# A change to a kernel

A Trainium2 kernel in raw Bass. Each change is traced through the code before it is run; then its result is given, and at the end why.

## The inputs

From the reference program:

~~~python
kernel_name = 'mk_adj_resnorm_d4_adj_r2_2fde83'
~~~

The reference program's inputs, by name, type and shape:

~~~text
x: float32 [16, 512, 128]
adj: float32 [512, 512]
L0_gnn_weight: float32 [128, 128]
L0_gnn_bias: float32 [128]
L1_gnn_w3_w: float32 [128, 256]
L1_gnn_w3_b: float32 [128]
L1_gnn_u3_w: float32 [128, 128]
L1_gnn_u3_b: float32 [128]
L1_gnn_w4_w: float32 [128, 256]
L1_gnn_w4_b: float32 [128]
L1_gnn_w5_w: float32 [128, 256]
L1_gnn_w5_b: float32 [128]
L1_gnn_u5_w: float32 [128, 128]
L1_gnn_u5_b: float32 [128]
L2_gnn_W: float32 [128, 128]
L2_gnn_b: float32 [128]
L3_gnn_W: float32 [2, 128, 128]
L3_gnn_e: float32 [1, 128]
L3_gnn_bias: float32 [128]
~~~

## The kernel

This version passes the check below. Parts that the changes do not touch are left out, as marked.

~~~python
from contextlib import ExitStack
import concourse.bass as bass
from concourse import mybir
P = 128
B, N, D = 16, 512, 128
T = N // P
STEPS = 5
EPS_NORM, EPS_LN = 1e-12, 1e-5
NEG = -9000000000000000.0
LOWEST = -3.0e38
COUNT_CAP = 200.0
F32 = mybir.dt.float32
F32R = mybir.dt.float32r
BF16 = mybir.dt.bfloat16
I32 = mybir.dt.int32
ALU = mybir.AluOpType
ACT = mybir.ActivationFunctionType
L0, L2, L3 = 0, STEPS + 1, STEPS + 2
UNITS = B * (STEPS + 3)
LAST = B * STEPS
BLOCK = 32
BLOCKS = P // BLOCK
AFTER = B * (STEPS + 1)
SWAPPED = [*range(B, LAST), *range(AFTER, AFTER + B)]
LAGS = {"turn": (0, 0, 0, 0), "add": (2, 1, None, None), "stats": (2, 1, 1, 1), "norm": (4, 3, 2, 2), "split": (5, 4, 12, None),
        "cross": (5, None, 10, None), "back": (6, None, 13, None)}
RING = 8
LAST_PROMPT = 10
IN_STEP = 10
SLOTS = UNITS + 1 + LAGS["norm"][3] + 1
def stage(u):
    return u // B
def is_step(u):
    return B <= u < AFTER
def is_inner(u):
    return B <= u < LAST
def turn_lag(u):
    if stage(u) == L0:
        return 2
    if not is_step(u):
        return 1
    k = u - LAST
    return 4 + k // 4 if k <= IN_STEP else k - 5
def lag(what, u):
    if what == "add" and B - 2 <= u < B:
        return 1
    if stage(u) == L0 and what in ("stats", "norm", "split", "cross", "back"):
        return LAGS[what][0] + max(0, u - LAST_PROMPT)
    return LAGS[what][0 if stage(u) == L0 else 1 if is_step(u) else stage(u) - L2 + 2]
NORMED = sorted((u for u in range(UNITS) if not is_inner(u)), key=lambda u: (u + turn_lag(u), -u))
ADDED = [*range(B - 3), B - 2, B - 3, B - 1]
SPLIT = sorted((u for u in NORMED if stage(u) != L3), key=lambda u: u + turn_lag(u) + lag("split", u))
def norms_at(s, what):
    return [u for u in NORMED if lag(what, u) is not None and u + turn_lag(u) + lag(what, u) == s]
def by_dve(n):
    return T // 2 if n <= LAST_PROMPT or is_step(n) and n - LAST >= IN_STEP - 2 else 0
SHARED = [u for u in NORMED if by_dve(u)]
HALVES = (slice(0, T // 2), slice(T // 2, T))
ADJ_AT = 9
BEFORE_AT = 2
OWNER_AT = 4
WEIGHTS_AT = 13
CHOSEN_AT = [B + 10 + 3 * k for k in range(T)]
LATE_AT = [at + 2 for at in CHOSEN_AT]
VALUE_AT = [at + 2 for at in CHOSEN_AT]
SUM_AT = VALUE_AT[-1] + 4
WHOLE_AT = SUM_AT + T + 1
L2_AT = WHOLE_AT + T + 3
assert L2_AT + T <= 4 * B
DIAG_AT = LAST
DIAG_EXP_AT = AFTER + 3
EXP_AT = AFTER + 5
INV_AT = EXP_AT + T
MIX_AT = EXP_AT + T + 1
assert MIX_AT + T <= UNITS - B
DOWN_AT = 1 + LAGS["cross"][2]
OUT_AT = 1 + LAGS["norm"][3]
def turns_at(s):
    found = []
    if s == ADJ_AT:
        found.append(("adj", 0))
    if MIX_AT <= s < MIX_AT + T:
        found.append(("mix", s - MIX_AT))
    found += [("back", u) for u in norms_at(s, "cross") if stage(u) == L0]
    if s == BEFORE_AT:
        found.append(("before", 0))
    if s == OWNER_AT:
        found.append(("owner", 0))
    if WEIGHTS_AT <= s < WEIGHTS_AT + 2:
        found.append(("weights", s - WEIGHTS_AT))
    if s in CHOSEN_AT:
        found.append(("chosen", CHOSEN_AT.index(s)))
    if s in VALUE_AT:
        found.append(("value", VALUE_AT.index(s)))
    found += [("result", u) for u in norms_at(s, "turn") if is_step(u)]
    return found
TURNS = [x for s in range(SLOTS) for x in turns_at(s)]
TURN_NO = {x: i for i, x in enumerate(TURNS)}
SWAP_LAG = 6
Z_BEHIND = 0
def swaps(u):
    return sum(v <= u and v % 2 == u % 2 for v in SWAPPED)
def swap_lag(u):
    return 3 if is_step(u) else DOWN_AT
def read_by_act(turn):
    return turn[0] == "back"
def reads(k):
    return sum(read_by_act(x) == read_by_act(TURNS[k]) for x in TURNS[:k + 1])
def nth(order, u):
    return order.index(u) + 1
def flat(v):
    return v.rearrange("p a n -> p (a n)")
def graph_layers(nc, x, adj, w0, b0, w3, b3, u3, ub3, w4, b4, w5, b5, u5, ub5, w2, b2, wl3, e, bl3, mix_dram, d_dram, swap_dram, out):
    with ExitStack() as ctx:
        def sb(name, shape, dt=F32):
            return ctx.enter_context(nc.sbuf_tensor(name, shape, dt))
        def sem(name):
            return ctx.enter_context(nc.semaphore(name))
        def bank(name):
            return ctx.enter_context(nc.psum_tensor(name, [P, N], F32))
        res = sb("res", [P, B, T, D])
        nat_hi = sb("nat_hi", [P, B, T, D], F32R)
        nat_lo = sb("nat_lo", [P, B, T, D], F32R)
        feat = sb("feat", [P, B, N])
        adj_hi = sb("adj_hi", [P, T, N], F32R)
        adj_lo = sb("adj_lo", [P, T, N], F32R)
        with nc.sbuf_tensor("mix", [P, T, N], F32) as mix:
            pass
        eye_hi = sb("eye_hi", [P, T, N], F32R)
        with nc.sbuf_tensor("chosen", [P, T, N], F32R) as chosen:
            pass
        with ExitStack() as again:
            _, d_cols = (again.enter_context(nc.sbuf_tensor(n, [P, w], F32)) for n, w in (("above_d_cols", (T - 1) * N), ("d_cols", N)))
        eye_lo = sb("eye_lo", [P, T, N], F32R)
        later = sb("later", [P, T, N])
        with nc.sbuf_tensor("rows", [P, T, N], F32) as rows:
            pass
        with nc.sbuf_tensor("share_rows", [P, 2, N], F32) as share_rows:
            pass
        feat_hi, feat_lo, reset_hi, reset_lo = (sb(n, [P, N], F32R) for n in ("feat_hi", "feat_lo", "reset_hi", "reset_lo"))
        agg_hi = sb("agg_hi", [P, 2, N], F32R)
        with nc.sbuf_tensor("agg_all", [P, 2, N], F32) as agg_all:
            pass
        agg_lo = sb("agg_lo", [P, 2, N], F32R)
        gate_r = sb("gate_r", [P, 2, N])
        gate_z = sb("gate_z", [P, 2, N])
        cand = sb("cand", [P, 2, N])
        W_R, W_ZR, W_H, U_GATE, U_CAND = range(5)
        w_hi = sb("w_hi", [P, 5, D], F32R)
        w_lo = sb("w_lo", [P, 5, D], F32R)
        W_L0, W_L2, W_L3, W_SELF = range(4)
        with ExitStack() as again:
            _, owner_hi, owner_lo = (again.enter_context(nc.sbuf_tensor(n, [P, w * P], t))
# ... lines 154 to 159 left out
        ident = sb("ident", [P, P])
        ones = sb("ones", [P, P])
        B_R, B_Z, B_H = range(3)
# ... lines 163 to 174 left out
        SHARE_DIAG, SHARE_REST = range(2)
        shares = sb("shares", [P, 2, T])
        before, upto = (gate_r[:, 1, i:i + 1] for i in range(2))
# ... lines 178 to 194 left out
        turn_ps = [bank(f"turn_ps{i}") for i in range(2)]
# ... lines 196 to 218 left out
        x_hi_made, x_lo_made = sem("x_hi_made"), sem("x_lo_made")
        agg_done, agg_hi_made, agg_lo_made = sem("agg_done"), sem("agg_hi_made"), sem("agg_lo_made")
        gate_done = sem("gate_done")
        z_done, cand_done = sem("z_done"), sem("cand_done")
        feat_hi_made, feat_lo_made = sem("feat_hi_made"), sem("feat_lo_made")
        r_made = sem("r_made")
        reset_made, reset_hi_made, reset_lo_made = sem("reset_made"), sem("reset_hi_made"), sem("reset_lo_made")
        z_made, cand_made = sem("z_made"), sem("cand_made")
        diff_made, move_made, state_made = sem("diff_made"), sem("move_made"), sem("state_made")
        turned = sem("turned")
        weighed = sem("weighed")
        swapped, swap_hi_made, swap_lo_made = sem("swapped"), sem("swap_hi_made"), sem("swap_lo_made")
        swap_out, swap_in = ([sem(f"{n}{i}") for i in range(2)] for n in ("swap_out", "swap_in"))
        turn_read, turn_read_act, rows_read = sem("turn_read"), sem("turn_read_act"), sem("rows_read")
        squared, length_made, shift_made = sem("squared"), sem("length_made"), sem("shift_made")
        seeded, bias_seeded, bits_set = sem("seeded"), sem("bias_seeded"), sem("bits_set")
        half_done, eps_added, last_normed = sem("half_done"), sem("eps_added"), sem("last_normed")
        mean_negated = sem("mean_negated")
        statted, aggregated = sem("statted"), sem("aggregated")
        rstd_made = sem("rstd_made")
        normed, normed_act = sem("normed"), sem("normed_act")
        split_hi_made, split_lo_made = sem("split_hi_made"), sem("split_lo_made")
        l2_hi_made, mix_hi_made = sem("l2_hi_made"), sem("mix_hi_made")
        def sums(n):
            return res[:, n % B, :, :] if n < AFTER else layer_ps[n % 4][:, :].rearrange("p (t d) -> p t d", t=T)
        def last_sums():
            one, two = layer_ps[(UNITS - 1) % 4], agg_ps[UNITS % 2]
            return [ps[:, :].rearrange("p (t d) -> p t d", t=T)[:, part, :] for ps, part in zip((one, two), HALVES)]
        def wait_normed(eng, u):
            if by_dve(u):
                eng.wait_ge(normed, nth(SHARED, u))
            if by_dve(u) < T:
                eng.wait_ge(normed_act, nth(NORMED, u))
        block = ctx.enter_context(nc.Block())
        @block.sync
        def _(sp):
            def col(v):
                return v.rearrange("(d o) -> d o", o=1)
            def row(v):
                return v.rearrange("(o d) -> o d", o=1)
            def load_x(b):
                sp.dma_start(res[:, b, :, :], x[b].rearrange("(p t) d -> p t d", t=T)).then_inc(x_in[b], 16)
            for t in range(T):
                if t == T // 2:
# ... lines 263 to 279 left out
            sp.dma_start(e_last[:, :], e[0:1, P - 1:P].to_broadcast([P, 1])).then_inc(param_in, 16)
            for b in range(5, B):
                load_x(b)
            sp.wait_ge(eye_lo_made, T)
            sp.dma_start(adj_hi[:, :, :].bitcast(F32), eye_hi[:, :, :].bitcast(F32)).then_inc(adj_copied, 16)
            sp.dma_start(adj_lo[:, :, :].bitcast(F32), eye_lo[:, :, :].bitcast(F32)).then_inc(adj_copied, 16)
            cells = mix_dram.rearrange("n m -> (n m)")[0:N * N:N + 1].rearrange("(p t) -> p t", t=T)
            def swap(u):
                sp.wait_ge(swapped, nth(SWAPPED, u))
                sp.dma_start(swap_dram[u % B], cand[:, u % 2, :]).then_inc(swap_out[u % 2], 16)
            def swap_back(u):
                sp.wait_ge(swap_out[u % 2], 16 * swaps(u))
                if swaps(u) > 1:
                    sp.wait_ge(swap_in[u % 2], 16 * BLOCKS * (swaps(u) - 1))
                if u >= AFTER:
                    sp.wait_ge(turn_read, reads(TURN_NO["result", u - B]))
                blocks = swap_dram[u % B].rearrange("(a i) (k q d) -> a q i k d", a=BLOCKS, q=BLOCKS, k=T)
                for j in range(BLOCKS):
                    part = slice(j * BLOCK, (j + 1) * BLOCK)
                    if u < AFTER:
                        to = nat_lo[part, u % B, :, :].rearrange("i k (a d) -> i k a d", a=BLOCKS).bitcast(F32)
                        sp.dma_start(to, blocks[:, j].rearrange("a i k d -> i k a d")).then_inc(swap_in[u % 2], 16)
                    else:
                        to = feat[part, u % B, :].rearrange("d (k q i) -> d k q i", k=T, q=BLOCKS)
                        rows_of = swap_dram[u % B].rearrange("(q d) (k a i) -> a d k q i", q=BLOCKS, k=T, a=BLOCKS)
                        sp.dma_start(to, rows_of[j]).then_inc(swap_in[u % 2], 16)
            def slot(s):
                for u in SWAPPED:
                    if u + swap_lag(u) == s:
                        swap(u)
                for u in SWAPPED:
                    if u + swap_lag(u) + 1 == s:
                        swap_back(u)
                if s - 1 in VALUE_AT:
                    k = VALUE_AT.index(s - 1)
                    sp.wait_ge(max_made, k + 1)
                    sp.dma_start(mix_dram.rearrange("(p t) m -> p t m", t=T)[:, k, :], mix[:, k, :]).then_inc(mix_stored, 16)
                k = s - LATE_AT[-1] - 1
                if 0 <= k < T:
                    sp.wait_ge(late_added, T)
                    if k:
                        sp.wait_ge(rows_again, 16 * k)
                    sp.dma_start(later[:, k, :], adj.rearrange("(p t) m -> t p m", t=T)[k]).then_inc(rows_again, 16)
                if s == LATE_AT[-1] + 1:
                    sp.dma_start(w_all[:, W_SELF, :], wl3[0]).then_inc(last_in, 16)
                    sp.dma_start(w_all[:, W_L3, :], wl3[1]).then_inc(last_in, 16)
                if s == SUM_AT + 2:
                    sp.wait_ge(const_made, consts)
                    sp.wait_ge(mix_stored, 16 * T)
                    sp.dma_start(diag[:, :], cells, allow_slow_non_contiguous=True).then_inc(diag_in, 16)
                if s == WHOLE_AT + 3:
                    sp.wait_ge(d_stored, 16)
                    sp.wait_ge(turned, TURN_NO["value", T - 1] + 1)
                    sp.dma_start(d_cols[:, :], d_dram[0:1, :].to_broadcast([P, N])).then_inc(d_cols_in, 16)
                if s == L2_AT:
                    sp.wait_ge(diag_in, 16)
                    sp.dma_start(cells, lowest[:, :], allow_slow_non_contiguous=True).then_inc(diag_cut, 16)
                k = s - L2_AT - T
                if 0 <= k < T:
                    sp.wait_ge(diag_cut, 16)
                    sp.wait_ge(l2_lo_made, T)
                    sp.dma_start(later[:, k, :], mix_dram.rearrange("(p t) m -> t p m", t=T)[k]).then_inc(mix_loaded, 16)
                if s == INV_AT + 1:
                    sp.wait_ge(mix_loaded, 16 * T)
                    sp.wait_ge(shares_made, 2)
                    sp.dma_start(mix_dram[0:2].rearrange("a (t p) -> p a t", p=P), shares[:, :, :],
                                 allow_slow_non_contiguous=True).then_inc(shares_stored, 16)
                if s == INV_AT + 3:
                    sp.wait_ge(shares_stored, 16)
                    sp.wait_ge(gate_done, AFTER)
                    sp.wait_ge(cand_done, AFTER - B)
                    sp.dma_start(share_rows[:, :, :], mix_dram[0:2, :].rearrange("(o a) n -> o a n", o=1)
                                 .to_broadcast([P, 2, N])).then_inc(share_rows_in, 16)
                u = s - OUT_AT
                if UNITS - B <= u < UNITS - 1:
                    wait_normed(sp, u)
                    sp.dma_start(out[u % B].rearrange("(p t) d -> p t d", t=T), res[:, u % B, :, :]).then_inc(stored, 16)
            for s in range(SLOTS):
                slot(s)
            sp.wait_ge(last_normed, 1)
            sp.dma_start(out[B - 1].rearrange("(p t) d -> p t d", t=T), res[:, B - 1, :, :]).then_inc(stored, 16)
            sp.wait_ge(stored, 16 * B)
        PARAMS = 15 * 16
        @block.scalar
        def _(act):
            act.wait_ge(const_made, consts)
            act.activation(exp_sum[:, 0:1], neg[:, :], ACT.Sigmoid)
            for t in range(T):
                if t == 1:
                    act.wait_ge(x_in[0], 16)
                    act.activation(nat_hi[:, 0, :, :], res[:, 0, :, :], ACT.Copy).then_inc(x_hi_made, 1)
                act.wait_ge(eye_turned, t + 1)
                act.activation(eye_hi[:, :, t * P:(t + 1) * P], prep_ps[t][:, :].rearrange("p (k i) -> p k i", k=T),
                               ACT.Copy).then_inc(eye_hi_made, 1)
            for b in range(1, 3):
                act.wait_ge(x_in[b], 16)
                act.activation(nat_hi[:, b, :, :], res[:, b, :, :], ACT.Copy).then_inc(x_hi_made, 1)
            def norm(n, first, end):
                i = NORMED.index(n)
                act.wait_ge(rstd_made, i + 1)
                act.wait_ge(shift_made, i + 1)
                summed = sums(n)
                for t in range(first, end):
                    last = act.activation(res[:, n % B, t, :], summed[:, t, :], ACT.Identity,
                                          scale=rstd[:, i % RING, t:t + 1], bias=shift[:, i % RING, t:t + 1])
                if end == T:
                    last.then_inc(normed_act, 1)
            def slot(s):
                u = s - 2
                if is_step(u):
                    act.wait_ge(z_done, u - B + 1)
                    if u >= B + 2:
                        act.wait_ge(move_made, u - B - 1)
                    act.activation(gate_z[:, u % 2, :], gate_ps[u % 2][:, :], ACT.Sigmoid,
                                   bias=bias[:, B_Z:B_Z + 1]).then_inc(z_made, 1)
                for n in norms_at(s, "split"):
                    if stage(n) != L3:
                        wait_normed(act, n)
                        act.activation(nat_hi[:, n % B, :, :], res[:, n % B, :, :], ACT.Copy).then_inc(split_hi_made, 1)
                for n in norms_at(s, "back"):
                    if stage(n) == L0:
                        k = TURN_NO["back", n]
                        act.wait_ge(turned, k + 1)
                        act.activation(feat[:, n, :], turn_ps[k % 2][:, :], ACT.Copy).then_inc(turn_read_act, 1)
                for n in norms_at(s, "norm"):
                    if stage(n) == L0:
                        norm(n, by_dve(n), T)
                if s < UNITS - B:
                    act.wait_ge(agg_done, s + 1)
                    if s >= 2:
                        act.wait_ge(gate_done, s - 1)
                    act.activation((agg_hi if is_step(s) else agg_all)[:, s % 2, :], agg_ps[s % 2][:, :],
                                   ACT.Copy).then_inc(agg_hi_made, 1)
                k = s - MIX_AT
                if 0 <= k < T:
                    n = TURN_NO["mix", k]
                    act.wait_ge(turned, n + 1)
                    act.wait_ge(agg_done, AFTER)
                    act.activation(adj_hi[:, k, :], turn_ps[n % 2][:, :], ACT.Copy).then_inc(mix_hi_made, 1)
                if s == DIAG_EXP_AT:
                    act.wait_ge(diag_less_max, 1)
# ... lines 421 to 433 left out
                    if is_step(u - 2):
                        act.wait_ge(reset_lo_made, u - 2 - B + 1)
                    act.activation(gate_r[:, u % 2, :], gate_ps[u % 2][:, :], ACT.Sigmoid,
                                   bias=bias[:, B_R:B_R + 1]).then_inc(r_made, 1)
                if is_step(s):
                    if s == B:
                        act.wait_ge(turned, TURN_NO["adj", 0] + 1)
                    if s > B:
                        act.wait_ge(gate_done, s)
                    act.wait_ge(turn_read_act, min(s - B + 1, B) if s < 2 * B else B)
                    if s >= 2 * B:
                        act.wait_ge(state_made, s - 2 * B + 1)
                    act.activation(feat_hi[:, :], feat[:, s % B, :], ACT.Copy).then_inc(feat_hi_made, 1)
                for n in norms_at(s, "norm"):
                    if by_dve(n) == 0 and B <= n < UNITS - 1:
                        norm(n, 0, T // 2)
                u = s - 1
                if is_step(u):
                    act.wait_ge(reset_made, u - B + 1)
                    if u > B:
                        act.wait_ge(cand_done, u - B)
                    act.activation(reset_hi[:, :], gate_r[:, u % 2, :], ACT.Copy).then_inc(reset_hi_made, 1)
                u = s - SWAP_LAG
                if is_inner(u):
                    act.wait_ge(swap_in[u % 2], 16 * BLOCKS * swaps(u))
                    act.activation(flat(nat_hi[:, u % B, :, :]), flat(nat_lo[:, u % B, :, :]).bitcast(F32),
                                   ACT.Copy).then_inc(swap_hi_made, 1)
                for n in norms_at(s, "norm"):
                    if stage(n) != L0 and n < UNITS - 1:
# ... lines 463 to 469 left out
                if s < B:
# ... lines 471 to 473 left out
                    if s >= 4:
                        act.wait_ge(rows_read, nth(ADDED, s - 4))
                    act.activation(layer_ps[s % 4][:, :].rearrange("p (t d) -> p t d", t=T),
                                   bias_rows[:, C_L0:C_L0 + 1, :].to_broadcast([P, T, D]), ACT.Copy).then_inc(bias_seeded, 1)
                if s + 3 < B:
                    act.wait_ge(x_in[s + 3], 16)
                    act.activation(nat_hi[:, s + 3, :, :], res[:, s + 3, :, :], ACT.Copy).then_inc(x_hi_made, 1)
                if s == ADJ_AT:
                    n = TURN_NO["adj", 0]
                    act.wait_ge(turned, n + 1)
                    act.wait_ge(adj_copied, 32)
                    for k in range(T):
# ... lines 486 to 526 left out
        def _(pool):
            steps = [0]
            def link(ins):
                steps[0] += 1
                ins.then_inc(chain_pool, 1)
                pool.wait_ge(chain_pool, steps[0])
# ... lines 533 to 543 left out
            pool.iota(kcol_int[:, :], [[1, 1]], base=1, channel_multiplier=1).then_inc(const_made, 1)
            pool.wait_ge(const_made, consts)
            def slot(s):
                u = s - SWAP_LAG - 1
                if is_inner(u):
                    pool.wait_ge(swap_hi_made, u - B + 1)
                    pool.wait_ge(agg_hi_made, s + 1)
                    pool.tensor_tensor(flat(nat_lo[:, u % B, :, :]), flat(nat_lo[:, u % B, :, :]).bitcast(F32),
                                       flat(nat_hi[:, u % B, :, :]).bitcast(F32), ALU.subtract).then_inc(swap_lo_made, 1)
                for n in norms_at(s, "back"):
                    if stage(n) == L2:
                        pool.wait_ge(share_rows_in, 16)
                        pool.wait_ge(swap_in[n % 2], 16 * BLOCKS * swaps(n))
                        if s < UNITS:
                            pool.wait_ge(agg_done, s + 1)
                        pool.tensor_tensor(feat[:, n % B, :], feat[:, n % B, :], share_rows[:, SHARE_DIAG, :],
                                           ALU.mult).then_inc(weighed, 1)
                if s == 2:
                    pool.wait_ge(param_in, PARAMS)
                    for i, at in enumerate((RAW_W4, RAW_W3, RAW_W5)):
                        link(pool.tensor_tensor(folded[:, i, :], raw[:, at:at + D], raw[:, at + D:at + 2 * D], ALU.add))
                    for i, a, b in ((B_R, 1, 3), (B_Z, 0, 3), (B_H, 2, 4)):
                        pool.tensor_tensor(bias[:, i:i + 1], bias_raw[:, a:a + 1], bias_raw[:, b:b + 1], ALU.add)
                    pool.tensor_tensor(folded[:, 1, :], folded[:, 1, :], folded[:, 0, :], ALU.subtract).then_inc(folded_made, 1)
                for n in norms_at(s, "turn"):
                    if stage(n) == L0:
                        r = length[:, n % 4, :]
                        pool.wait_ge(squared, T * (n + 1))
                        link(pool.tensor_scalar(r, r, EPS_NORM ** 2, None, ALU.max))
                        pool.tensor_tensor(r, r, half[:, :], ALU.pow).then_inc(length_made, 1)
                for n in norms_at(s, "stats"):
                    i = NORMED.index(n)
                    if n >= UNITS - 2:
                        pool.wait_ge(eps_added, n - UNITS + 3)
                        pool.tensor_tensor(rstd[:, i % RING, :], mean_var[:, i % RING, :, 1], half[:, :],
                                           ALU.pow).then_inc(rstd_made, 1)
                        if n == UNITS - 2:
                            pool.wait_ge(mean_negated, 1)
                            pool.wait_ge(rstd_made, i + 1)
                            pool.tensor_tensor(shift[:, i % RING, :], shift[:, i % RING, :], rstd[:, i % RING, :],
                                               ALU.mult).then_inc(shift_made, 1)
                        continue
                    pool.wait_ge(aggregated, i + 1)
                    r = mean_var[:, i % RING, :, 1]
                    back = shift[:, i % RING, :]
                    link(pool.tensor_scalar(back, mean_var[:, i % RING, :, 0], -1.0, None, ALU.mult))
                    link(pool.tensor_scalar(r, r, EPS_LN, None, ALU.add))
                    pool.tensor_tensor(rstd[:, i % RING, :], r, half[:, :], ALU.pow).then_inc(rstd_made, 1)
                    pool.wait_ge(rstd_made, i + 1)
                    pool.tensor_tensor(back, back, rstd[:, i % RING, :], ALU.mult).then_inc(shift_made, 1)
                if s == SUM_AT + T:
                    pool.wait_ge(row_sum_made, T)
                    link(pool.tensor_scalar(row_sum[:, :], row_sum[:, :], 1.0, None, ALU.add))
                    pool.tensor_tensor(row_d[:, :], row_sum[:, :], half[:, :], ALU.pow).then_inc(row_d_made, 1)
                if s == DIAG_AT:
                    pool.wait_ge(max_made, T)
                    pool.wait_ge(diag_in, 16)
                    pool.tensor_tensor(diag[:, :], diag[:, :], row_max[:, :], ALU.add).then_inc(diag_less_max, 1)
# ... lines 602 to 604 left out
        def _(dve):
            steps = [0]
            def link(ins):
                steps[0] += 1
                ins.then_inc(chain_dve, 1)
                dve.wait_ge(chain_dve, steps[0])
            def last_norm(i):
# ... lines 612 to 630 left out
                dve.tensor_tensor(res[:, B - 1, :, :], res[:, B - 1, :, :],
                                  rstd[:, i % RING, :, None].to_broadcast([P, T, D]), ALU.mult).then_inc(last_normed, 1)
            def x_lo(b):
                dve.wait_ge(x_hi_made, b + 1)
                dve.tensor_tensor(nat_lo[:, b, :, :], res[:, b, :, :], nat_hi[:, b, :, :].bitcast(F32),
                                  ALU.subtract).then_inc(x_lo_made, 1)
            dve.memset(zeros[:, :].bitcast(F32), 0.0).then_inc(zeros_made, 1)
            def mask_rows(t):
                dve.wait_ge(adj_in[t], 16)
                dve.tensor_scalar(mask[:, t * N:(t + 1) * N], rows[:, t, :], 0.0, None, ALU.is_gt).then_inc(mask_made, 1)
            for t in range(T):
# ... lines 642 to 647 left out
                dve.tensor_tensor(eye_lo[:, :, cols], prep_ps[t][:, :].rearrange("p (k i) -> p k i", k=T),
                                  eye_hi[:, :, cols].bitcast(F32), ALU.subtract).then_inc(eye_lo_made, 1)
            x_lo(1)
            x_lo(2)
            mask_rows(2)
            mask_rows(3)
            def slot(s):
                def turn_of(*key):
                    dve.wait_ge(turned, TURN_NO[key] + 1)
                    return turn_ps[TURN_NO[key] % 2]
                for n in norms_at(s, "cross"):
                    if stage(n) == L2:
                        wait_normed(dve, n)
                        if n - 2 >= AFTER:
                            dve.wait_ge(swap_out[n % 2], 16 * swaps(n - 2))
                        dve.transpose(cand[:, n % 2, :], flat(res[:, n % B, :, :])).then_inc(swapped, 1)
                if s == BEFORE_AT + 1:
                    link(dve.tensor_copy(kk, kk_int))
                    link(dve.tensor_copy(kcol[:, :], kcol_int[:, :]))
                    dve.tensor_copy(before[:, :], turn_of("before", 0)[:, 0:1]).then_inc(turn_read, 1)
                    dve.wait_ge(turn_read, reads(TURN_NO["before", 0]))
                    link(dve.tensor_tensor(upto[:, :], before[:, :], count[:, T * N - 1:T * N], ALU.add))
                    link(dve.tensor_scalar(owner, kk, before[:, 0:1], None, ALU.is_gt))
# ... lines 671 to 676 left out
                if s == OWNER_AT + 1:
# ... lines 678 to 680 left out
                    dve.scalar_tensor_tensor(out=owner_lo[:, :], in0=ps, scalar=e_col[:, 0:1],
                                             in1=owner_hi[:, :].bitcast(F32), op0=ALU.mult,
                                             op1=ALU.subtract).then_inc(turn_read, 1)
                k = s - WEIGHTS_AT - 1
                if 0 <= k < 2:
# ... lines 686 to 689 left out
                    dve.tensor_tensor(w_lo[:, w, :], ps[:, 0:cols].rearrange("p (a d) -> p a d", d=D),
                                      w_hi[:, w, :].bitcast(F32), ALU.subtract).then_inc(turn_read, 1)
                if s - 1 in CHOSEN_AT:
                    k = CHOSEN_AT.index(s - 1)
                    dve.tensor_scalar(chosen[:, k, :], turn_of("chosen", k)[:, :], kcol[:, 0:1], None,
                                      ALU.is_equal).then_inc(turn_read, 1)
                if s - 1 in VALUE_AT:
                    k = VALUE_AT.index(s - 1)
                    dve.wait_ge(late_added, k + 1)
                    dve.tensor_tensor_reduce(out=mix[:, k, :], in0=mix[:, k, :], in1=turn_of("value", k)[:, :],
                                             scale=1.0, scalar=LOWEST, op0=ALU.add, op1=ALU.max,
                                             accum_out=row_max[:, k:k + 1]).then_inc(turn_read, 1)
                    dve.wait_ge(turn_read, reads(TURN_NO["value", k]))
                    dve.tensor_scalar(row_max[:, k:k + 1], row_max[:, k:k + 1], -1.0, None, ALU.mult).then_inc(max_made, 1)
# ... lines 704 to 768 left out
                if is_step(s):
                    dve.wait_ge(feat_hi_made, s - B + 1)
                    dve.tensor_tensor(feat_lo[:, :], feat[:, s % B, :], feat_hi[:, :].bitcast(F32),
                                      ALU.subtract).then_inc(feat_lo_made, 1)
                u = s - 1
                if is_step(u):
                    dve.wait_ge(reset_hi_made, u - B + 1)
                    dve.tensor_tensor(reset_lo[:, :], gate_r[:, u % 2, :], reset_hi[:, :].bitcast(F32),
                                      ALU.subtract).then_inc(reset_lo_made, 1)
                u = s - 2
                if is_step(u):
# ... lines 780 to 782 left out
                for n in norms_at(s, "stats"):
# ... lines 784 to 787 left out
                    if is_step(n):
                        dve.wait_ge(turn_read, reads(TURN_NO["result", n]))
                    elif n < B:
                        dve.wait_ge(rows_read, nth(ADDED, n))
                    else:
                        dve.wait_ge(gate_done, n + 1)
# ... lines 794 to 797 left out
                    for t in range(T):
                        last = dve.bn_aggr(mean_var[:, i % RING, t, :], stats[:, i % 4, t, :])
                    last.then_inc(aggregated, 1)
                    if n == UNITS - 2:
                        mean, var = (mean_var[:, i % RING, :, j] for j in range(2))
                        dve.wait_ge(aggregated, i + 1)
                        dve.tensor_scalar(var, var, EPS_LN, None, ALU.add).then_inc(eps_added, 1)
                        dve.tensor_scalar(shift[:, i % RING, :], mean, -1.0, None, ALU.mult).then_inc(mean_negated, 1)
                for n in norms_at(s, "split"):
                    if stage(n) != L3:
                        dve.wait_ge(split_hi_made, nth(SPLIT, n))
                        dve.tensor_tensor(nat_lo[:, n % B, :, :], res[:, n % B, :, :],
                                          nat_hi[:, n % B, :, :].bitcast(F32), ALU.subtract).then_inc(split_lo_made, 1)
                k = s - MIX_AT
                if 0 <= k < T:
                    dve.wait_ge(mix_hi_made, k + 1)
                    dve.tensor_tensor(adj_lo[:, k, :], turn_ps[TURN_NO["mix", k] % 2][:, :],
                                      adj_hi[:, k, :].bitcast(F32), ALU.subtract).then_inc(turn_read, 1)
                if s + 3 < B:
                    x_lo(s + 3)
                if s == ADJ_AT:
                    dve.wait_ge(adj_hi_made, 1)
                    for k in range(T):
                        own = slice(k * P, (k + 1) * P)
                        last = dve.tensor_tensor(adj_lo[:, k, own], turn_ps[TURN_NO["adj", 0] % 2][:, own],
                                                 adj_hi[:, k, own].bitcast(F32), ALU.subtract)
                    last.then_inc(turn_read, 1)
                if s == 0:
                    dve.wait_ge(const_made, consts)
                    dve.wait_ge(mask_made, T)
                    dve.tensor_tensor_scan(count, mask, cap[:, 0:1].to_broadcast([P, T * N]), 0.0, ALU.add,
                                           ALU.min).then_inc(counted, 1)
                if s in LATE_AT:
                    k = LATE_AT.index(s)
# ... lines 832 to 838 left out
                if 0 <= k < T:
# ... lines 840 to 843 left out
                    dve.wait_ge(l2_whole, 2 * k + 1)
                    dve.tensor_tensor(later[:, k, own], later[:, k, own], ident[:, :], ALU.add).then_inc(l2_whole, 1)
                k = s - L2_AT
                if 0 <= k < T:
                    dve.wait_ge(l2_hi_made, k + 1)
                    dve.scalar_tensor_tensor(out=eye_lo[:, k, :], in0=later[:, k, :],
                                             scalar=row_d[:, k:k + 1], in1=eye_hi[:, k, :].bitcast(F32), op0=ALU.mult,
                                             op1=ALU.subtract).then_inc(l2_lo_made, 1)
                k = s - L2_AT + 1
                if 0 <= k < T:
# ... lines 854 to 875 left out
        def _(pe):
# ... lines 877 to 882 left out
            def turn_rows(to, m, k):
                for t in range(T):
                    last = pe.transpose(to[:, t * P:(t + 1) * P], m[:, t, k:k + T * (P - 1) + 1:T], ident[:, :])
                return last
            def turn_chunk(t):
                pe.wait_ge(adj_in[t], 16)
                for k in range(T):
                    block = prep_ps[t][:, k * P:(k + 1) * P]
                    last = pe.transpose(block, rows[:, t, k:k + T * (P - 1) + 1:T], ident[:, :])
                    if k == t:
                        last = pe.matmul(block, ident[:, :], ident[:, :], start=False, stop=True,
                                         skip_group_check=True)
                last.then_inc(eye_turned, 1)
            def first_sums(half, part):
                cols = slice(half * (N // 2), (half + 1) * (N // 2))
                x, m = (nat_lo if part == 1 else nat_hi), (eye_lo if part == 2 else eye_hi)
                for k in range(T):
                    last = pe.matmul(agg_ps[0][:, cols], x[:, 0, k, :], m[:, k, cols], start=part == 0 and k == 0,
                                     stop=part == 2 and k == T - 1)
                return last
# ... lines 903 to 918 left out
            def product(ps, w, hi, lo, start, stop, lo_made=None, count=0):
                pe.matmul(ps, w_hi[:, w, :], hi, start=start, stop=False, skip_group_check=True)
                pe.matmul(ps, w_lo[:, w, :], hi, start=False, stop=False, skip_group_check=True)
                if lo_made is not None:
                    pe.wait_ge(lo_made, count)
                return pe.matmul(ps, w_hi[:, w, :], lo, start=False, stop=stop, skip_group_check=True)
            def by_rows(ps, m, w, stop):
                for t in range(T):
                    last = pe.matmul(ps[:, t * P:(t + 1) * P], m[:, t * P:(t + 1) * P], w_all[:, w, :], start=False,
                                     stop=stop, skip_group_check=True)
                return last
# ... lines 930 to 961 left out
            def candidate(u):
                if u >= B + 2:
                    pe.wait_ge(cand_made, u - 2 - B + 1)
                else:
                    pe.wait_ge(rows_read, nth(ADDED, u - 2))
                product(cand_ps[u % 2][:, :], W_H, agg_hi[:, u % 2, :], agg_lo[:, u % 2, :], True, False)
            def update_gate(u):
                pe.wait_ge(r_made, u - B + 1)
                product(gate_ps[u % 2][:, :], W_ZR, agg_hi[:, u % 2, :], agg_lo[:, u % 2, :], False,
                        True).then_inc(z_done, 1)
            def slot(s):
                if 0 < s < UNITS:
                    if s < B:
                        pe.wait_ge(x_lo_made, s + 1)
                    elif 2 * B <= s < AFTER:
                        pe.wait_ge(swap_lo_made, s - 2 * B + 1)
                    else:
                        pe.wait_ge(split_lo_made, nth(SPLIT, s - B))
                    if is_step(s - 2):
                        pe.wait_ge(agg_lo_made, s - 2 - B + 1)
                    elif s >= 2:
                        pe.wait_ge(agg_hi_made, s - 1)
                    if s == B:
                        pe.wait_ge(turn_read, reads(TURN_NO["adj", 0]))
                    if s == AFTER:
                        pe.wait_ge(l2_lo_made, T)
                    m_hi, m_lo = (adj_hi, adj_lo) if is_step(s) or stage(s) == L3 else (eye_hi, eye_lo)
                    b, ps = s % B, agg_ps[s % 2][:, :]
                    for k in range(T):
                        if s == AFTER + B:
                            pe.wait_ge(turn_read, reads(TURN_NO["mix", k]))
                        pe.matmul(ps, nat_hi[:, b, k, :], m_hi[:, k, :], start=(k == 0), stop=False)
                        pe.matmul(ps, nat_hi[:, b, k, :], m_lo[:, k, :], start=False, stop=False)
                        last = pe.matmul(ps, nat_lo[:, b, k, :], m_hi[:, k, :], start=False, stop=(k == T - 1))
                        if k == Z_BEHIND and is_step(s - 2):
                            update_gate(s - 2)
                    last.then_inc(agg_done, 1)
                u = s - 2
                if is_step(u):
# ... lines 1001 to 1006 left out
                if is_step(u):
                    if is_step(u - 2):
                        pe.wait_ge(z_made, u - 2 - B + 1)
                    else:
                        pe.wait_ge(rows_read, nth(ADDED, u - 4))
                    if u == B:
                        pe.wait_ge(turn_read, reads(TURN_NO["weights", 1]))
                    pe.wait_ge(feat_hi_made, u - B + 1)
                    product(gate, U_GATE, feat_hi[:, :], feat_lo[:, :], True, False, feat_lo_made, u - B + 1)
                    pe.wait_ge(agg_hi_made, u + 1)
                    product(gate, W_R, *parts, False, True, agg_lo_made, u - B + 1).then_inc(gate_done, 1)
                    if u >= B + 2:
                        candidate(u)
                elif 0 <= u < UNITS:
                    layer(u)
                for kind, i in turns_at(s):
                    k = TURN_NO[kind, i]
                    to = turn_ps[k % 2]
                    if k >= 2:
                        if read_by_act(TURNS[k - 2]):
                            pe.wait_ge(turn_read_act, reads(k - 2))
                        if k - 1 > sum(map(read_by_act, TURNS[:k - 1])):
                            pe.wait_ge(turn_read, sum(not read_by_act(x) for x in TURNS[:k - 1]))
                    if kind == "result":
                        pe.wait_ge(state_made, i - B + 1)
                        for t in range(T):
                            last = pe.transpose(to[:, t * P:(t + 1) * P], feat[:, i % B, t * P:(t + 1) * P], ident[:, :])
                    elif kind == "back":
                        wait_normed(pe, i)
                        for t in range(T):
                            last = pe.transpose(to[:, t * P:(t + 1) * P], res[:, i % B, t, :], ident[:, :])
                    elif kind == "adj":
                        for k in range(T):
                            last = pe.transpose(to[:, k * P:(k + 1) * P], rows[:, k, k:k + T * (P - 1) + 1:T], ident[:, :])
                    elif kind == "mix":
                        pe.wait_ge(exp_made, T)
                        last = turn_rows(to, later, i)
                    elif kind == "before":
                        pe.wait_ge(counted, 1)
                        last = pe.matmul(to[:, 0:1], tri, count[:, T * N - 1:T * N], start=True, stop=True)
# ... lines 1047 to 1060 left out
                    elif kind == "value":
                        pe.wait_ge(turn_read, reads(TURN_NO["chosen", i]))
                        pe.matmul(to[:, :], owner_hi[:, :], chosen[:, i, :], start=True, stop=False)
                        last = pe.matmul(to[:, :], owner_lo[:, :], chosen[:, i, :], start=False, stop=True)
                    last.then_inc(turned, 1)
                u = s - 1
                if B <= u < B + 2:
# ... lines 1068 to 1070 left out
_INS = ['x', 'adj', 'L0_gnn_weight', 'L0_gnn_bias', 'L1_gnn_w3_w', 'L1_gnn_w3_b', 'L1_gnn_u3_w', 'L1_gnn_u3_b',
        'L1_gnn_w4_w', 'L1_gnn_w4_b', 'L1_gnn_w5_w', 'L1_gnn_w5_b', 'L1_gnn_u5_w', 'L1_gnn_u5_b', 'L2_gnn_W',
        'L2_gnn_b', 'L3_gnn_W', 'L3_gnn_e', 'L3_gnn_bias']
def kernel(**inputs):
# ... lines 1075 to 1079 left out
    for name in _INS:
        a = np.ascontiguousarray(inputs[name])
        arrays[f"in_{name}"] = a
        args.append(nc.dram_tensor(f"in_{name}", a.shape, mybir.dt.from_np(a.dtype), kind="ExternalInput").ap())
    args.append(nc.dram_tensor("mix_rows", (N, N), F32, kind="Internal").ap())
    args.append(nc.dram_tensor("d_cols_row", (1, N), F32, kind="Internal").ap())
    args.append(nc.dram_tensor("state_blocks", (B, P, N), F32, kind="Internal").ap())
    args.append(nc.dram_tensor("out", (B, N, D), F32, kind="ExternalOutput").ap())
# ... lines 1088 to 1091 left out
~~~

## The check

Each version is built for the chip and then run in the instruction-level simulator with its race detector on. The run must end, and the outputs must be finite and agree with the reference within bounds. A version can fail by a data race, a semaphore race, a deadlock, NaN or inf, wrong values, a read of memory that it has not written, or a refusal by the build. The simulator fills memory that was never written with NaN and refuses most reads of bytes that still belong to an earlier tile. The race detector takes semaphore waits and drains, with what follows from them, as order. Queue order serves between TensorE's matmuls and transposes, except in the row-tile case below; on another engine it does not order a compute instruction's write after an earlier compute instruction's read, whatever the distance. It also counts as data races, when nothing orders them, two engines on one PSUM bank and 32-partition quadrant, reads included; two matmuls from different row tiles of one tiling mode into one bank and quadrant; and two Pool instructions in which different Q7 cores both read or both write the same 16 partitions, the cores being counted from each operand's start partition. A wait on an engine's compute instruction covers its earlier compute instructions. Most reads of SBUF or PSUM bytes last written under another tensor's name are refused, padding included.

## Change 1, to the kernel above

~~~diff
--- before.py
+++ after.py
@@ -81,7 +81,6 @@
         found.append(("adj", 0))
     if MIX_AT <= s < MIX_AT + T:
         found.append(("mix", s - MIX_AT))
-    found += [("back", u) for u in norms_at(s, "cross") if stage(u) == L0]
     if s == BEFORE_AT:
         found.append(("before", 0))
     if s == OWNER_AT:
@@ -102,10 +101,9 @@
     return sum(v <= u and v % 2 == u % 2 for v in SWAPPED)
 def swap_lag(u):
     return 3 if is_step(u) else DOWN_AT
-def read_by_act(turn):
-    return turn[0] == "back"
 def reads(k):
-    return sum(read_by_act(x) == read_by_act(TURNS[k]) for x in TURNS[:k + 1])
+    return k + 1
+STAGED_HIGH = 8
 def nth(order, u):
     return order.index(u) + 1
 def flat(v):
@@ -131,6 +129,8 @@
             pass
         with ExitStack() as again:
             _, d_cols = (again.enter_context(nc.sbuf_tensor(n, [P, w], F32)) for n, w in (("above_d_cols", (T - 1) * N), ("d_cols", N)))
+        with nc.sbuf_tensor("late_staged", [P, 2, N], F32) as late_staged:
+            pass
         eye_lo = sb("eye_lo", [P, T, N], F32R)
         later = sb("later", [P, T, N])
         with nc.sbuf_tensor("rows", [P, T, N], F32) as rows:
@@ -138,6 +138,8 @@
         with nc.sbuf_tensor("share_rows", [P, 2, N], F32) as share_rows:
             pass
         feat_hi, feat_lo, reset_hi, reset_lo = (sb(n, [P, N], F32R) for n in ("feat_hi", "feat_lo", "reset_hi", "reset_lo"))
+        with nc.sbuf_tensor("early_staged", [P, 2, N], F32) as early_staged:
+            pass
         agg_hi = sb("agg_hi", [P, 2, N], F32R)
         with nc.sbuf_tensor("agg_all", [P, 2, N], F32) as agg_all:
             pass
@@ -229,7 +231,9 @@
         weighed = sem("weighed")
         swapped, swap_hi_made, swap_lo_made = sem("swapped"), sem("swap_hi_made"), sem("swap_lo_made")
         swap_out, swap_in = ([sem(f"{n}{i}") for i in range(2)] for n in ("swap_out", "swap_in"))
-        turn_read, turn_read_act, rows_read = sem("turn_read"), sem("turn_read_act"), sem("rows_read")
+        turn_read, rows_read = sem("turn_read"), sem("rows_read")
+        back_swapped, x_low_made, back_low_made = sem("back_swapped"), sem("x_low_made"), sem("back_low_made")
+        back_out, back_in = ([sem(f"{n}{i}") for i in range(2)] for n in ("back_out", "back_in"))
         squared, length_made, shift_made = sem("squared"), sem("length_made"), sem("shift_made")
         seeded, bias_seeded, bits_set = sem("seeded"), sem("bias_seeded"), sem("bits_set")
         half_done, eps_added, last_normed = sem("half_done"), sem("eps_added"), sem("last_normed")
@@ -239,6 +243,8 @@
         normed, normed_act = sem("normed"), sem("normed_act")
         split_hi_made, split_lo_made = sem("split_hi_made"), sem("split_lo_made")
         l2_hi_made, mix_hi_made = sem("l2_hi_made"), sem("mix_hi_made")
+        def staged(n):
+            return (early_staged if n <= STAGED_HIGH else late_staged)[:, n % 2, :]
         def sums(n):
             return res[:, n % B, :, :] if n < AFTER else layer_ps[n % 4][:, :].rearrange("p (t d) -> p t d", t=T)
         def last_sums():
@@ -286,6 +292,8 @@
             cells = mix_dram.rearrange("n m -> (n m)")[0:N * N:N + 1].rearrange("(p t) -> p t", t=T)
             def swap(u):
                 sp.wait_ge(swapped, nth(SWAPPED, u))
+                if u < 2 * B:
+                    sp.wait_ge(back_in[u % 2], 16 * BLOCKS * ((u - B) // 2 + 1))
                 sp.dma_start(swap_dram[u % B], cand[:, u % 2, :]).then_inc(swap_out[u % 2], 16)
             def swap_back(u):
                 sp.wait_ge(swap_out[u % 2], 16 * swaps(u))
@@ -303,7 +311,24 @@
                         to = feat[part, u % B, :].rearrange("d (k q i) -> d k q i", k=T, q=BLOCKS)
                         rows_of = swap_dram[u % B].rearrange("(q d) (k a i) -> a d k q i", q=BLOCKS, k=T, a=BLOCKS)
                         sp.dma_start(to, rows_of[j]).then_inc(swap_in[u % 2], 16)
+            def back(n):
+                sp.wait_ge(back_swapped, n + 1)
+                sp.dma_start(swap_dram[n], staged(n)).then_inc(back_out[n % 2], 16)
+            def back_to_rows(n):
+                sp.wait_ge(back_out[n % 2], 16 * (n // 2 + 1))
+                if n >= 2:
+                    sp.wait_ge(back_in[n % 2], 16 * BLOCKS * (n // 2))
+                rows_of = swap_dram[n].rearrange("(q d) (k a i) -> a d k q i", q=BLOCKS, k=T, a=BLOCKS)
+                for j in range(BLOCKS):
+                    to = feat[j * BLOCK:(j + 1) * BLOCK, n, :].rearrange("d (k q i) -> d k q i", k=T, q=BLOCKS)
+                    sp.dma_start(to, rows_of[j]).then_inc(back_in[n % 2], 16)
             def slot(s):
+                for n in norms_at(s, "cross"):
+                    if stage(n) == L0:
+                        back(n)
+                for n in norms_at(s - 1, "cross"):
+                    if stage(n) == L0:
+                        back_to_rows(n)
                 for u in SWAPPED:
                     if u + swap_lag(u) == s:
                         swap(u)
@@ -396,11 +421,6 @@
                     if stage(n) != L3:
                         wait_normed(act, n)
                         act.activation(nat_hi[:, n % B, :, :], res[:, n % B, :, :], ACT.Copy).then_inc(split_hi_made, 1)
-                for n in norms_at(s, "back"):
-                    if stage(n) == L0:
-                        k = TURN_NO["back", n]
-                        act.wait_ge(turned, k + 1)
-                        act.activation(feat[:, n, :], turn_ps[k % 2][:, :], ACT.Copy).then_inc(turn_read_act, 1)
                 for n in norms_at(s, "norm"):
                     if stage(n) == L0:
                         norm(n, by_dve(n), T)
@@ -408,6 +428,8 @@
                     act.wait_ge(agg_done, s + 1)
                     if s >= 2:
                         act.wait_ge(gate_done, s - 1)
+                    if B <= s < B + 2:
+                        act.wait_ge(back_out[s % 2], 16 * (STAGED_HIGH // 2 + 1 - s % 2))
                     act.activation((agg_hi if is_step(s) else agg_all)[:, s % 2, :], agg_ps[s % 2][:, :],
                                    ACT.Copy).then_inc(agg_hi_made, 1)
                 k = s - MIX_AT
@@ -440,7 +462,8 @@
                         act.wait_ge(turned, TURN_NO["adj", 0] + 1)
                     if s > B:
                         act.wait_ge(gate_done, s)
-                    act.wait_ge(turn_read_act, min(s - B + 1, B) if s < 2 * B else B)
+                    if s < 2 * B:
+                        act.wait_ge(back_in[s % 2], 16 * BLOCKS * ((s - B) // 2 + 1))
                     if s >= 2 * B:
                         act.wait_ge(state_made, s - 2 * B + 1)
                     act.activation(feat_hi[:, :], feat[:, s % B, :], ACT.Copy).then_inc(feat_hi_made, 1)
@@ -550,6 +573,15 @@
                     pool.wait_ge(agg_hi_made, s + 1)
                     pool.tensor_tensor(flat(nat_lo[:, u % B, :, :]), flat(nat_lo[:, u % B, :, :]).bitcast(F32),
                                        flat(nat_hi[:, u % B, :, :]).bitcast(F32), ALU.subtract).then_inc(swap_lo_made, 1)
+                if s + 2 < B and s:
+                    pool.wait_ge(x_hi_made, s + 3)
+                    pool.tensor_tensor(flat(nat_lo[:, s + 2, :, :]), flat(res[:, s + 2, :, :]),
+                                       flat(nat_hi[:, s + 2, :, :]).bitcast(F32), ALU.subtract).then_inc(x_low_made, 1)
+                for n in norms_at(s - 1, "split"):
+                    if stage(n) == L0:
+                        pool.wait_ge(split_hi_made, nth(SPLIT, n))
+                        pool.tensor_tensor(flat(nat_lo[:, n, :, :]), flat(res[:, n, :, :]),
+                                           flat(nat_hi[:, n, :, :]).bitcast(F32), ALU.subtract).then_inc(back_low_made, 1)
                 for n in norms_at(s, "back"):
                     if stage(n) == L2:
                         pool.wait_ge(share_rows_in, 16)
@@ -656,6 +688,13 @@
                     dve.wait_ge(turned, TURN_NO[key] + 1)
                     return turn_ps[TURN_NO[key] % 2]
                 for n in norms_at(s, "cross"):
+                    if stage(n) == L0:
+                        wait_normed(dve, n)
+                        if n >= 2:
+                            dve.wait_ge(back_out[n % 2], 16 * (n // 2))
+                        if n == STAGED_HIGH + 1:
+                            dve.wait_ge(agg_done, B)
+                        dve.transpose(staged(n), flat(res[:, n, :, :])).then_inc(back_swapped, 1)
                     if stage(n) == L2:
                         wait_normed(dve, n)
                         if n - 2 >= AFTER:
@@ -804,7 +843,7 @@
                         dve.tensor_scalar(var, var, EPS_LN, None, ALU.add).then_inc(eps_added, 1)
                         dve.tensor_scalar(shift[:, i % RING, :], mean, -1.0, None, ALU.mult).then_inc(mean_negated, 1)
                 for n in norms_at(s, "split"):
-                    if stage(n) != L3:
+                    if is_step(n):
                         dve.wait_ge(split_hi_made, nth(SPLIT, n))
                         dve.tensor_tensor(nat_lo[:, n % B, :, :], res[:, n % B, :, :],
                                           nat_hi[:, n % B, :, :].bitcast(F32), ALU.subtract).then_inc(split_lo_made, 1)
@@ -813,8 +852,6 @@
                     dve.wait_ge(mix_hi_made, k + 1)
                     dve.tensor_tensor(adj_lo[:, k, :], turn_ps[TURN_NO["mix", k] % 2][:, :],
                                       adj_hi[:, k, :].bitcast(F32), ALU.subtract).then_inc(turn_read, 1)
-                if s + 3 < B:
-                    x_lo(s + 3)
                 if s == ADJ_AT:
                     dve.wait_ge(adj_hi_made, 1)
                     for k in range(T):
@@ -971,12 +1008,16 @@
                         True).then_inc(z_done, 1)
             def slot(s):
                 if 0 < s < UNITS:
-                    if s < B:
+                    if s < 3:
                         pe.wait_ge(x_lo_made, s + 1)
+                    elif s < B:
+                        pe.wait_ge(x_low_made, s - 2)
+                    elif s < 2 * B:
+                        pe.wait_ge(back_low_made, s - B + 1)
                     elif 2 * B <= s < AFTER:
                         pe.wait_ge(swap_lo_made, s - 2 * B + 1)
                     else:
-                        pe.wait_ge(split_lo_made, nth(SPLIT, s - B))
+                        pe.wait_ge(split_lo_made, nth(SPLIT, s - B) - B)
                     if is_step(s - 2):
                         pe.wait_ge(agg_lo_made, s - 2 - B + 1)
                     elif s >= 2:
@@ -1023,18 +1064,11 @@
                     k = TURN_NO[kind, i]
                     to = turn_ps[k % 2]
                     if k >= 2:
-                        if read_by_act(TURNS[k - 2]):
-                            pe.wait_ge(turn_read_act, reads(k - 2))
-                        if k - 1 > sum(map(read_by_act, TURNS[:k - 1])):
-                            pe.wait_ge(turn_read, sum(not read_by_act(x) for x in TURNS[:k - 1]))
+                        pe.wait_ge(turn_read, reads(k - 2))
                     if kind == "result":
                         pe.wait_ge(state_made, i - B + 1)
                         for t in range(T):
                             last = pe.transpose(to[:, t * P:(t + 1) * P], feat[:, i % B, t * P:(t + 1) * P], ident[:, :])
-                    elif kind == "back":
-                        wait_normed(pe, i)
-                        for t in range(T):
-                            last = pe.transpose(to[:, t * P:(t + 1) * P], res[:, i % B, t, :], ident[:, :])
                     elif kind == "adj":
                         for k in range(T):
                             last = pe.transpose(to[:, k * P:(k + 1) * P], rows[:, k, k:k + T * (P - 1) + 1:T], ident[:, :])
~~~

### Trace

1. The diff, hunk by hunk.
- `turns_at`: the 16 "back" turns go, so `TURNS` indices and `turn_ps[k % 2]` banks shift.
- `reads(k)` becomes `k + 1`; `STAGED_HIGH = 8`.
- New names: `late_staged` [P,2,N] allocated and released just before `eye_lo`; `early_staged` [P,2,N] just before `agg_hi`.
- Semaphores: `turn_read_act` goes; `back_swapped`, `x_low_made`, `back_low_made`, `back_out` x2, `back_in` x2 arrive.
- SP: `back(n)`, `back_to_rows(n)` through `swap_dram`; `swap` waits on `back_in` for u < 32.
- ACT: the PSUM copy to `feat` goes; `back_out` waits before `agg_hi` at s = 16, 17; `back_in` waits before `feat_hi`.
- Pool: x low parts for b = 3..15; L0 low parts one slot after the split.
- DVE: transposes into `staged(n)`; `x_lo(s + 3)` and the L0 split go.
- PE: new low-part counts, a simpler turn wait, no "back" transposes.

2. Turn counts. The remaining kinds shown each give one `turn_read` from DVE, so `reads(k) = k + 1` matches a single reader. PE waits `reads(k - 2)` = k - 1 reads before reusing the bank. The removed wait on `turn_read_act` served only "back". This holds for the printed kinds; part of the weights read is left out.

3. Is the new low-part count right? Pool slot s makes b = s + 2, s = 1..13, giving b = 3..15 and `x_low_made` = b - 2. PE waits `s - 2`: 1 at s = 3, 13 at s = 15. Its `x_hi_made, s + 3` is b + 1; ACT makes b = s + 3 one slot earlier. DVE still makes 1 and 2 in the prologue, and the `s < 3` wait matches.

4. L0 split: its slot is n + 7 for n <= 10, then 19, 21, 23, 25, 27 for n = 11..15. Pool follows at 8..28. PE at s = 16 needs count 1, at s = 31 needs 16 (Pool slot 28). For later units `nth(SPLIT, ...) - B` subtracts the 16 L0 entries, which sort first; DVE now gives `split_lo_made` only for `is_step(n)`. Operands are SBUF, so Pool may touch them, and both inputs start at partition 0, keeping each core on its own partitions.

5. Is the layout right after block transpose and DMA? The DVE transpose works in 32×32 blocks. `rows_of` and the destination rearrange are the ones the L2 `swap_back` uses to write `feat`, with the same source form `flat(res[...])`. The destination steps one partition per `d` in dim 0 and stays inside the row otherwise. `feat` gets all 512 columns of every 32-partition part before `back_in` adds 64.

6. Do `swap_dram` and `feat` waits cover their reads? `back_to_rows(n)` waits `16 * (n // 2 + 1)` on its parity: n = 0 gives 16, n = 15 gives 128. ACT at s = 16 + n waits 64 * (n // 2 + 1): s = 31 wants 512. `swap(16 + n)` waits the same before overwriting `swap_dram[n]`. The parities are issued with a wait for the previous completion, so a partial count cannot come from a later transfer: `back(n + 2)` needs a transpose that waited for `back_out` of n.

7. `early_staged` lies over `agg_hi`. Units 0..8 use it, n = 8 in slot 15. ACT writes `agg_hi[:, 0]` at s = 16 after `back_out[0] >= 80`, five even units, and `agg_hi[:, 1]` at s = 17 after 64, four odd units. L0 slots write `agg_all`, which lies over `agg_lo`. This region is closed by those two waits.

8. `late_staged` lies over the first 4 KiB per partition of `eye_lo`. The first writer is n = 9 in slot 16, after `agg_done >= B`, so all 16 L0 aggregates have finished reading `eye_lo`. The DMA copy of `eye_lo` to `adj_lo` was covered earlier: ACT waits `adj_copied` 32 in slot 9 and DVE then waits `adj_hi_made`.

9. Who else owns those bytes? `chosen` [P,T,N] was also opened and released between `eye_hi` and `eye_lo`, so it starts at the same address. Thus `chosen[:, 0, :]` is `late_staged[:, 0, :]` and `chosen[:, 1, :]` is `late_staged[:, 1, :]`. `CHOSEN_AT` is 26, 29, 32, 35, so DVE writes them in slots 27, 30, 33, 36. The late units run in cross slots 16, 17, 19, 21, 23, 25, 27 for n = 9..15. Unit 14 goes to half 0 in slot 25; `back(14)` then reads it by DMA.

10. What orders DVE's slot-27 write of `chosen[:, 0, :]` after that DMA's read? A wait for `back_out[0] >= 128` would do it. DVE waits on `back_out[0]` last for n = 14, with `16 * (14 // 2)` = 112, which covers n = 12. In slot 27 the transpose of n = 15 waits `back_out[1] >= 112`, covering n = 13. The write's own line waits only `turned`, from PE slot 26. The printed waiter for 128 is SP in `back_to_rows(14)`, slot 26.

11. Could that SP wait reach DVE indirectly? SP's first instructions after it are the unit-14 `feat` transfers, then in slot 26 `swap(23)` and `swap_back(22)`. ACT reads `feat` of unit 14 in slot 30 and the `swap_in` of u = 22 in slot 28, both later. `swap_out` of u = 23 guards `cand[:, 1, :]` for u = 25, whose candidate matmul is in PE slot 27, after "chosen" 0 was turned in PE slot 26. `swap(22)` in slot 25 is issued after `back(14)`, yet issuing alone proves nothing about the latter's completion. PE slot 26 needs `feat_hi_made` for u = 25, thus `back_in` of unit 9; DVE's slot 26 `feat_lo` reaches unit 10. None of these waits is on unit 14's `back_out` before the write.

12. Could left-out lines supply it? The left-out DVE parts are unchanged by the diff, hence cannot name `back_out` or `back_in`. The printed `chosen` block is complete. The write and the DMA read of half 0 likely stay unordered. Half 1 has a similar overlap, unit 15 in slot 27 against `chosen[:, 1]` in slot 30; by then the swap chain may order it through later SP instructions, with lines left out.

13. Deadlock? DVE slot 16 waits for PE slot 15's aggregate, fed by Pool slot 13. SP slot 16 needs DVE's transpose from slot 16. Every such wait printed points backward in slots or to the same slot. Seven added semaphores against one removed cannot be totalled, since declarations are left out.

14. Weighing: counts, layout and early staging hold. The late staging likely conflicts with `chosen`: no wait was found that keeps DVE from writing half 0 while the unit-14 DMA still reads it, and the detector counts missing order whatever the timing. Forecast: a data race on those SBUF bytes. The remaining doubt is an ordering chain through the left-out step lines.

Verdict before the run: it fails with a data race (chance of passing: 17 in 100).

### Result

The version deadlocked.

~~~text
DeadlockException: Deadlock detected!
simulate(): machine quiescent with 19 timeline(s) still parked — deadlock:
  core 0 I-10766: parked on SemWait { wait: SyncWait { sync_type: semaphore, id: 216, ant_name: Some("split_lo_made"), wait_mode: sem_ge_imm, wait_value: Some(17), wait_reg: None }, receive_overhead_ns: 12 }
  core 0 I-3196: parked on SemWait { wait: SyncWait { sync_type: semaphore, id: 165, ant_name: Some("agg_done"), wait_mode: sem_ge_imm, wait_value: Some(112), wait_reg: None }, receive_overhead_ns: 4 }
  core 0 I-4090: parked on SemWait { wait: SyncWait { sync_type: semaphore, id: 165, ant_name: Some("agg_done"), wait_mode: sem_ge_imm, wait_value: Some(112), wait_reg: None }, receive_overhead_ns: 35 }
  core 0 I-6568: parked on SemWait { wait: SyncWait { sync_type: semaphore, id: 214, ant_name: Some("normed_act"), wait_mode: sem_ge_imm, wait_value: Some(45), wait_reg: None }, receive_overhead_ns: 7 }
[cut]
~~~

## Trying a fix

PE is parked on `split_lo_made` >= 17. `SPLIT` keeps units 80 to 95 and the L2 units 96 to 111. Units 95 and 96 share split slot 109, and `NORMED` puts 96 first, so `nth(SPLIT, 95) - B` is 17 at PE slot 111. DVE's changed condition `is_step(n)` gives only 16 increments. The `agg_done` waiters at 112 then starve; the message is cut. The change meant to move only L0 splits, so DVE must again make the L2 ones, whose `nat_lo` nobody else writes. Lowering PE's count would leave that data missing. Separately, steps 9 to 12 found DVE's `chosen` write unordered after the last `late_staged` reads, as far as they traced; waits for `back_out` at 128 order both halves.

~~~diff
--- before.py
+++ after.py
@@ -731,4 +731,6 @@
                 if s - 1 in CHOSEN_AT:
                     k = CHOSEN_AT.index(s - 1)
+                    if k < 2:
+                        dve.wait_ge(back_out[k], 16 * (B // 2))
                     dve.tensor_scalar(chosen[:, k, :], turn_of("chosen", k)[:, :], kcol[:, 0:1], None,
                                       ALU.is_equal).then_inc(turn_read, 1)
@@ -844,5 +846,5 @@
                         dve.tensor_scalar(shift[:, i % RING, :], mean, -1.0, None, ALU.mult).then_inc(mean_negated, 1)
                 for n in norms_at(s, "split"):
-                    if is_step(n):
+                    if stage(n) not in (L0, L3):
                         dve.wait_ge(split_hi_made, nth(SPLIT, n))
                         dve.tensor_tensor(nat_lo[:, n % B, :, :], res[:, n % B, :, :],
~~~

DVE now makes 32 split increments in `SPLIT` order, so PE's waits from 1 to 32 can all be met, and L2 low parts exist for L3. The `chosen` waits need `back(14)` and `back(15)`, issued in SP slots 25 and 27 before DVE slots 27 and 30, so no cycle is visible. The remaining risk is a race in a left-out line that the deadlock hid. Chance of passing: 77 in 100.

The patched version passed the check.

The run confirms that no parked wait remains and that outputs agree; the patched version was not run on a chip. The second hunk cures the deadlock, and L0 stays on Pool; the first hunk only adds waits and raises no count. The `chosen` waits are not proven needed by these runs and may be more order than needed. "steps 9 to 12 found DVE's `chosen` write unordered" goes too far: step 12 said it of half 0 only, and says that the swap chain "may order" half 1.

## Why change 1 failed

A wait for at least a count ends only if the increments on its semaphore can reach it; this follows from the code's arithmetic and the message. Before the change, `stage(n) != L3` let DVE serve all 48 entries of `SPLIT`, so each `nth` was reachable. A chip would likely hang too (not run): the Trainium skill's page on debugging hangs names unsatisfiable semaphore waits as a cause.

The trace in hindsight. Step 4 went wrong. It noted that DVE gives `split_lo_made` "only for `is_step(n)`" and that "16 L0 entries" are subtracted, then stopped. It never asked who serves L2 units 96..111, though the removed condition `stage(n) != L3` included them and `SPLIT` still counts them. Counting 16 increments against waits whose highest value is 48 - 16 = 32 would have shown the hang.

Step 13 looked only at slot direction, not at whether each count is reachable, and step 14 repeated that the counts hold.

The race forecast rests on steps 9 to 12, and neither run reported that race. The first run reported the deadlock, and the patched version has waits that order both halves. Step 12's "stay unordered" reaches further than the printed lines, because it relies on left-out step lines.

To carry over. When a producer's condition is narrowed because one stage moves to another engine, list every stage the old condition admitted, and compare total increments with the largest wait. The sort tie here decides only which wait parks first.
